# Two attention blocks and routed low-rank experts over token chunks

A Trainium2 kernel in raw Bass, and a series of changes to it. Each change is traced through the code, then its result is given.

The kernel walks four chunks of 512 tokens, each with eight passes of a first attention, four `hb` passes of a second attention, and two routed low-rank layers. Every operand given to `three` is held as a float32r high part and a low remainder, and `three` adds three products of them in PSUM, either in the four `ring` banks or in `att`. SP streams weight pieces through three `raw` buffers; ACT writes high parts and exponentials; Pool and the DVE write low parts, and the DVE does the softmax, the rotary terms and the sums. Each engine has its own instruction stream, and semaphores with cumulative counts, computed from the chunk and pass number, order one engine's writes before another's reads.

## The inputs

The reference program's inputs, by name, type and shape:

~~~text
x: float32 [64, 32, 512]
pos_BxS: int32 [64, 32]
itok_B_0_7: int32 [64]
mask_BxS_bf1: bool [64, 32]
L0_cond_wq: float32 [512, 4096]
L0_cond_wk: float32 [512, 1024]
L0_cond_wv: float32 [512, 1024]
L0_cond_wo: float32 [4096, 512]
L0_cond_aq: float32 [8, 512, 16]
L0_cond_bq: float32 [8, 16, 4096]
L0_cond_ak: float32 [8, 512, 16]
L0_cond_bk: float32 [8, 16, 1024]
L0_cond_av: float32 [8, 512, 16]
L0_cond_bv: float32 [8, 16, 1024]
L0_cond_ao: float32 [8, 4096, 16]
L0_cond_bo: float32 [8, 16, 512]
L0_attn_w_q: float32 [512, 512]
L0_attn_w_k: float32 [512, 512]
L0_attn_w_v: float32 [512, 512]
L0_attn_w_o: float32 [512, 512]
L0_cond2_W: float32 [512, 512]
L0_cond2_Wr: float32 [8, 512]
L0_cond2_A: float32 [8, 16, 512]
L0_cond2_B: float32 [8, 512, 16]
L0_ffn_W_base: float32 [512, 512]
L0_ffn_b_base: float32 [512]
L0_ffn_W_router: float32 [8, 512]
L0_ffn_A_stack: float32 [8, 16, 512]
L0_ffn_B_stack: float32 [8, 512, 16]
~~~

## The kernel

This version passes the check below. Parts that the changes do not touch are left out, as marked.

~~~python
from contextlib import ExitStack
import numpy as np
import concourse.bass as bass
from concourse import mybir
ALU = mybir.AluOpType
ACT = mybir.ActivationFunctionType
AX = mybir.AxisListType
F32 = mybir.dt.float32
F32R = mybir.dt.float32r
I32 = mybir.dt.int32
U8 = mybir.dt.uint8
B, T, DM = 64, 32, 512
TOKENS = B * T
P = 128
CT = 512
CHUNKS = TOKENS // CT
TILES = CT // P
KC = DM // P
KVH, GROUP, HD = 8, 4, 128
E, R = 8, 16
HEADS2, HD2 = 32, 16
THETA = 500000.0
LANG_BIAS, SCALING = 5.0, 2.0
FLT_MAX = 3.4028234663852886e38
PIECE = 5 * P
SLOTS = 11
RAWS = 3
CONTENTS = [13, 13, 13, 10, 10, 10, 10, 9, 10, 10, 10]
SLOT_BASE = [sum(CONTENTS[:s]) for s in range(SLOTS)]
LORA_A_SLOTS = [8, 9, 10]
WO_FIRST = {6: 0, 7: 0, 8: 1, 9: 1, 10: 1}
QKV2_FIRST = 8
OUT2_PIECES = [(3, 8), (4, 8), (5, 8), (7, 8)]
BO_PIECE = (6, 8)
ROUTED = [
# ... lines 36 to 38 left out
HEAD_ORDER = [8, 9, 10, 0, 1, 2, 3, 4, 5]
EPI_ORDER = [6, 7, 8, 9, 10]
MID_ORDER = [3, 4, 5, 6]
def _per_raw(n):
    return [len(range(r, n, RAWS)) for r in range(RAWS)]
RAW_HEAD, RAW_STEP, RAW_EPI, RAW_B, RAW_MID = map(_per_raw, (9, SLOTS, 5, 3, 4))
RAW_CHUNK = [8 * s + e + 4 * b + m + h
# ... lines 46 to 64 left out
PROJ = {"k": (0, 0), "v": (1, 0), "q0": (2, 0), "q1": (3, 0), "q2": (0, 1), "q3": (1, 1), "vT": (2, 1)}
WOUT = {"y0": (3, 0), "y1": (0, 0), "y2": (1, 0), "y3": (2, 0), "ho": (3, 1)}
N_LORA, N_PROJ, N_WO, N_ROUTE = [1, 1, 1, 0], [2, 2, 2, 1], [1, 1, 1, 2], [1, 1, 1, 0]
RING_CHUNK = [a + KVH * (b + w) + 1 + KC + 1 + 2 * r
              for a, b, w, r in zip(N_LORA, N_PROJ, N_WO, N_ROUTE)]
def ring_use(c, part, which, k=0):
    if part == "proj":
        b, at = PROJ[which]
        done = 0 if isinstance(k, int) and k == 0 else k - 1
        n = k * N_PROJ[b] + done * N_WO[b] + at + N_LORA[b]
    elif part == "wo":
        b, at = WOUT[which]
        n = (KVH if isinstance(k, int) and k == KVH else k + 1) * N_PROJ[b] + (k - 1) * N_WO[b] + at + N_LORA[b]
    elif part == "lora":
        b, n = which, 0
    else:
        b = which
        n = N_LORA[b] + KVH * (N_PROJ[b] + N_WO[b])
        if part != "bo":
            n = n + 1
            if part == "b":
                n = n + k
            else:
                n = n + KC
                if part == "route":
                    n = n + 1 + k * N_ROUTE[b]
    return b, n + c * RING_CHUNK[b]
C_FREQ, C_SIGN, C_EID, C_EVEN, C_ODD = range(5)
C_HM = 5
C_TIE = 13
C_E = 21
C_CAUSAL = 29
C_IDENT = 61
C_COLS = C_IDENT + P
# ... lines 99 to 114 left out
TWO_PI = 2 * np.pi
ROUND = 1.5 * 2.0 ** 23
PI_A = 6.28125
PI_B = float(np.float32(np.float32((TWO_PI - PI_A) * 2 ** 20).astype(np.int64) / 2 ** 20))
PI_C = float(np.float32(TWO_PI - PI_A - PI_B))
PI_IN = 3.1415925
N_TABLE = 16
N_ROUTING = 17
class Chain:
    def __init__(self, eng, sem, base):
        self.eng, self.sem, self.base, self.n = eng, sem, base, 0
    def then(self, ins):
        ins.then_inc(self.sem, 1)
        self.n += 1
        self.eng.wait_ge(self.sem, self.base + self.n)
def build(nc, xT, pos, idx, idx_tile, mask, bias, consts, stream, outT):
    with ExitStack() as ctx:
        def sb(name, shape, dt=F32):
            return ctx.enter_context(nc.sbuf_tensor(name, shape, dt))
        def sem(name):
            return ctx.enter_context(nc.semaphore(name))
# ... lines 136 to 173 left out
        ring = [ctx.enter_context(nc.psum_tensor(f"ring{b}", [P, CT], F32)) for b in range(4)]
        att = ctx.enter_context(nc.psum_tensor("att", [P, TILES, CT], F32))
# ... lines 176 to 195 left out
        QK = {"k": 0, "q0": 1, "q1": 2, "q2": 3, "q3": 4}
        def f(ap):
            return ap.bitcast(F32)
        def w_count(c, s, content):
            return c * CONTENTS[s] + (content + 1)
        def step_of(c, k):
            return c * KVH + k
        def soft(c, group):
            return c * 16 + group
        block = ctx.enter_context(nc.Block())
        @block.sync
        def _(sp):
            def load(c, part, j, slot, content, k=0):
                r, n = raw_use(c, part, j, k)
                sp.wait_ge(raw_free[r], n)
                src = stream[bass.ds(content + SLOT_BASE[slot], 1)].rearrange("o p n -> (o p) n")
                sp.dma_start(raw[r][:, :], src).then_inc(raw_full[r], 16)
            def load_head(c, part):
                for j, s in enumerate(HEAD_ORDER):
                    load(c, part, j, s, 0)
            sp.dma_start(cst[:, :], consts).then_inc(ld_const, 16)
            sp.dma_start(ffn_b[:, :], bias).then_inc(ld_const, 16)
            def load_chunk(c):
                sp.wait_ge(f_sum, c * KC)
                sp.dma_start(x_res[:, :, :].rearrange("p a t -> p (a t)"),
                             xT[bass.ds(c, 1)].rearrange("o p n -> (o p) n")).then_inc(ld_x, 16)
                for dst, src, s in ((idx_i, idx, ld_idx), (pos_i, pos, ld_pos)):
                    sp.dma_start(dst, src[bass.ds(c, 1)].rearrange("o p n -> (o p) n")).then_inc(s, 16)
                sp.dma_start(mask_u[:, :, :].rearrange("p a t -> p (a t)"),
                             mask[bass.ds(c, 1)].rearrange("o p n -> (o p) n")).then_inc(ld_mask, 16)
                sp.dma_start(idx_ti[:, :], idx_tile[bass.ds(c, 1)].rearrange("o p n -> (o p) n")).then_inc(ld_tile, 16)
# ... lines 227 to 229 left out
                def step(k):
                    for s in range(6):
                        load(c, "step", s, s, k + 1, k)
                    for s in range(6, SLOTS):
                        load(c, "step", s, s, k + WO_FIRST[s], k)
# ... lines 235 to 250 left out
        def _(pe):
            def three(out, w, x, start, stop):
                nc.tensor.matmul(out, w[0], x[0], start=start, stop=False)
                nc.tensor.matmul(out, w[1], x[0], start=False, stop=False)
                return nc.tensor.matmul(out, w[0], x[1], start=False, stop=stop)
            def w(s, a, n=P):
                return w_hi_t[s][:, a:a + n], w_lo_t[s][:, a:a + n]
            def open_bank(use):
                b, n = use
                pe.wait_ge(ring_free[b], n)
                return ring[b]
            def weights(c, s, content):
                pe.wait_ge(w_ok[s], w_count(c, s, content))
            def block_of(out, s, x, first=0, start=True, stop=True, n=KC):
                for a in range(n):
                    last = three(out, w(s, (first + a) * P), (x[0][:, a, :], x[1][:, a, :]),
                                 start and a == 0, stop and a == n - 1)
                return last
            def scores_and(kh, kl, count):
                for t in range(TILES):
                    cols = slice(t * P, (t + 1) * P)
                    last = three(att[:, t, :], (kh[:, cols], kl[:, cols]),
                                 (q_hi[:, :, cols], q_lo[:, :, cols]), True, True)
                last.then_inc(s_full, 1)
            def values(t):
                cols = slice(t * GROUP, (t + 1) * GROUP)
                return three(att[:, t, :], (v_hi[:, t, :], v_lo[:, t, :]),
                             (p_hi[:, cols, :, :], p_lo[:, cols, :, :]), True, True)
            def turn_v(use):
                out = open_bank(use)
                for t in range(TILES):
                    last = nc.tensor.transpose(out[:, t * P:(t + 1) * P], v_f[:, t * P:(t + 1) * P], ident)
                last.then_inc(ring_full[use[0]], 1)
            def wo_block(c, k, name):
                j = int(name[1]) if name != "ho" else 4
                s = 6 + j
                use = ring_use(c, "wo", name, k)
                out = open_bank(use)
                weights(c, s, k - 1 + WO_FIRST[s])
                block_of(out[:, :], s, (o_hi, o_lo)).then_inc(ring_full[use[0]], 1)
            def pv(c, k):
                pe.wait_ge(p_ok, soft(c, k) * 4)
                pe.wait_ge(s_evac, soft(c, k))
                b, n = ring_use(c, "proj", "vT", k - 1)
                pe.wait_ge(ring_free[b], n + 1)
                for t in range(TILES):
                    values(t).then_inc(pv_full, 1)
            pe.wait_ge(ld_const, 32)
            pe.wait_ge(zeroed, 2)
            with pe.Fori(0, CHUNKS) as c:
                pe.wait_ge(act_ok[0], c * 8 + KC)
                for j, s in enumerate(LORA_A_SLOTS):
                    use = ring_use(c, "lora", j)
                    out = open_bank(use)
                    weights(c, s, 0)
                    block_of(out[:, :], s, (act_hi[0], act_lo[0])).then_inc(ring_full[use[0]], 1)
                pe.wait_ge(h_ok, c * 6 + 3)
                def proj(k, name, slot, lora):
                    use = ring_use(c, "proj", name, k)
                    out = open_bank(use)
                    weights(c, slot, k)
                    block_of(out[:, :], slot, (act_hi[0], act_lo[0]), stop=False)
                    three(out[:, :], w(slot, KC * P), (h_hi[:, lora, :], h_lo[:, lora, :]),
                          False, True).then_inc(ring_full[use[0]], 1)
                def step(k, first=False):
# ... lines 316 to 323 left out
                    b, n = ring_use(c, "proj", "v", k)
                    pe.wait_ge(ring_free[b], n + 1)
                    turn_v(ring_use(c, "proj", "vT", k))
                    if not first:
# ... lines 328 to 330 left out
                    pe.wait_ge(qk_ok, step_of(c, k) * 5 + 5)
                    scores_and(k_hi, k_lo, None)
                    if not first:
                        wo_block(c, k, "y2")
                        wo_block(c, k, "y3")
                        wo_block(c, k, "ho")
                step(0, True)
                with pe.Fori(1, KVH) as k:
                    step(k)
                pv(c, KVH)
                pe.wait_ge(o_ok, (step_of(c, KVH)) * TILES)
                for name in WOUT:
                    wo_block(c, KVH, name)
                pe.wait_ge(h_ok, c * 6 + 4)
                s, content = BO_PIECE
                weights(c, s, content)
                for j in range(KC):
                    use = ring_use(c, "bo", j)
                    out = open_bank(use)
                    three(out[:, :], w(s, j * P), (h_hi[:, 0, :], h_lo[:, 0, :]), True, True)\
                        .then_inc(ring_full[use[0]], 1)
                with pe.Fori(0, KC) as hb:
                    pe.wait_ge(act_ok[1], c * 8 + KC)
                    for s in range(3):
                        use = ring_use(c, "b", s, hb)
                        out = open_bank(use)
                        weights(c, s, hb + QKV2_FIRST)
                        block_of(out[:, :], s, (act_hi[1], act_lo[1])).then_inc(ring_full[use[0]], 1)
                    b, n = ring_use(c, "b", 2, hb)
                    pe.wait_ge(ring_free[b], n + 1)
                    turn_v(ring_use(c, "b", 3, hb))
                    b, n = ring_use(c, "b", 1, hb)
                    pe.wait_ge(ring_free[b], n + 1)
                    quad = (c * KC + hb) * 2
                    for q in range(2):
                        pe.wait_ge(qx_ok, quad + q + 1)
                        if q:
                            pe.wait_ge(s_evac, soft(c, hb * 2 + 8 + q))
                        scores_and(k_hi, k_lo, None)
                    b, n = ring_use(c, "b", 3, hb)
                    pe.wait_ge(ring_free[b], n + 1)
                    for q in range(2):
                        pe.wait_ge(p_ok, soft(c, hb * 2 + 9 + q) * 4)
                        pe.wait_ge(s_evac, soft(c, hb * 2 + 10))
                        if q:
                            pe.wait_ge(o2_ok, (quad + q) * 2)
                        for t in range(TILES):
                            last = values(t)
                        last.then_inc(pv2_full, 1)
                    pe.wait_ge(o2_ok, (quad + 2) * 2)
                pe.wait_ge(o2_lo_ok, (c + 1) * KC)
                for j, (s, content) in enumerate(OUT2_PIECES):
                    use = ring_use(c, "out2", j)
                    out = open_bank(use)
                    weights(c, s, content)
                    block_of(out[:, :], s, (o_hi, o_lo)).then_inc(ring_full[use[0]], 1)
                for layer, ((sa, ca), pieces) in enumerate(ROUTED):
                    xh, xl = act_hi[layer], act_lo[layer]
                    pe.wait_ge(act_ok[layer], c * 8 + 8)
                    weights(c, sa, ca)
                    use = ring_use(c, "route", 0, layer)
                    out = open_bank(use)
                    for t in range(TILES):
                        cols = slice(t * P, (t + 1) * P)
                        for a in range(KC):
                            last = three(out[:, t * E:(t + 1) * E], (xh[:, a, cols], xl[:, a, cols]),
                                         w(sa, KC * P + a * E, E), a == 0, a == KC - 1)
                    last.then_inc(ring_full[use[0]], 1)
                    use = ring_use(c, "route", 1, layer)
                    out = open_bank(use)
# ... lines 401 to 407 left out
                    for t in range(TILES):
                        last = nc.tensor.transpose(out[:, t * P:(t + 1) * P],
                                                   gate_x[:, t, :, :].rearrange("p e r -> p (e r)"), ident)
                    last.then_inc(ring_full[use[0]], 1)
                    pe.wait_ge(h_ok, c * 6 + 5 + layer)
                    for j, (s, content) in enumerate(pieces):
# ... lines 414 to 416 left out
        def _(act):
            def copy(out, in_, scale=1.0):
                return nc.scalar.activation(out, in_, ACT.Copy, scale=scale)
            def split(c, part, j, slot, content, k=0):
                r, n = raw_use(c, part, j, k)
                act.wait_ge(raw_full[r], (n + 1) * 16)
                copy(w_hi_t[slot][:, :], raw[r][:, :]).then_inc(w_hi_ok[slot], 1)
            def split_head(c, part, which):
                for j, s in enumerate(HEAD_ORDER):
                    if s in which:
                        split(c, part, j, s, 0)
            def full(use):
                act.wait_ge(ring_full[use[0]], use[1] + 1)
                return ring[use[0]]
            def hidden(c, fill, at):
                act.wait_ge(h_f_ok, c * 6 + fill + 1)
                copy(h_hi[:, at, :], h_f[:, fill % 2, :]).then_inc(h_hi_ok, 1)
            def turned_v(use):
                out = full(use)
                copy(v_hi[:, :, :], out[:, :].rearrange("p (t d) -> p t d", t=TILES)).then_inc(v_hi_ok, 1)
            def scores_out(group, scale):
                act.wait_ge(s_full, group + 1)
                for b in range(4):
                    rows = slice(T * b, T * b + T)
                    src = att[rows, :, :].rearrange("p a (g t) -> p (a g) t", g=GROUP)[:, :, T * b:T * b + T]
                    last = copy(sT[rows, :, :], src, scale)
                last.then_inc(s_evac, 1)
            def exponent(group):
                act.wait_ge(smax, group * 8 + 4)
                nc.scalar.activation(sc[:, :, :], sc[:, :, :], ACT.Exp).then_inc(exp_ok, 1)
            def probs_hi(group):
                act.wait_ge(smax, group * 8 + 8)
                for b in range(4):
                    rows = slice(T * b, T * b + T)
                    last = copy(p_hi[rows, :, b, :], pT[rows, :, :])
                last.then_inc(p_hi_ok, 1)
            split_head(0, "prologue", HEAD_ORDER)
            act.wait_ge(ld_const, 32)
            act.wait_ge(zeroed, 2)
            with act.Fori(0, CHUNKS) as c:
                act.wait_ge(ld_x, (c + 1) * 16)
                for a in range(KC):
                    copy(act_hi[0][:, a, :], x_res[:, a, :]).then_inc(act_hi_ok[0], 1)
                act.wait_ge(table, c * N_TABLE + N_TABLE)
                nc.scalar.activation(sin_t[:, :], r_sin[:, 0, :], ACT.Sin, scale=cst[:, C_SIGN:C_SIGN + 1])\
                    .then_inc(trig_ok, 1)
                nc.scalar.activation(cos_t[:, :], r_sin[:, 1, :], ACT.Sin).then_inc(trig_ok, 1)
                for j in range(3):
                    hidden(c, j, j)
                def attention_out(k):
                    for t in range(TILES):
                        act.wait_ge(pv_full, step_of(c, k - 1) * TILES + t + 1)
                        copy(o_hi[:, :, t * P:(t + 1) * P],
                             att[:, t, :].rearrange("p (g n) -> p g n", g=GROUP)).then_inc(o_hi_ok, 1)
                def qk_out(k, name, dst):
                    act.wait_ge(rope_sum, step_of(c, k) * 5 + QK[name] + 1)
                    copy(dst, roped[:, QK[name] % 2, :]).then_inc(qk_hi_ok, 1)
                def step(k, first=False):
                    qk_out(k, "k", k_hi[:, :])
                    split(c, "step", 0, 0, k + 1, k)
                    use = ring_use(c, "proj", "v", k)
                    copy(v_f, full(use)[:, :]).then_inc(ring_free[use[0]], 1)
                    split(c, "step", 1, 1, k + 1, k)
                    qk_out(k, "q0", q_hi[:, 0, :])
                    split(c, "step", 2, 2, k + 1, k)
                    qk_out(k, "q1", q_hi[:, 1, :])
                    if not first:
                        attention_out(k)
                    split(c, "step", 3, 3, k + 1, k)
                    qk_out(k, "q2", q_hi[:, 2, :])
                    split(c, "step", 4, 4, k + 1, k)
                    qk_out(k, "q3", q_hi[:, 3, :])
                    turned_v(ring_use(c, "proj", "vT", k))
                    split(c, "step", 5, 5, k + 1, k)
                    for j, s in ((0, 6), (1, 7)):
                        if not first:
                            full(ring_use(c, "wo", f"y{j}", k))
                        split(c, "step", s, s, None, k)
                    group = soft(c, k)
                    scores_out(group, HD ** -0.5)
                    exponent(group)
                    for j, s in ((2, 8), (3, 9)):
                        if not first:
                            full(ring_use(c, "wo", f"y{j}", k))
                        split(c, "step", s, s, None, k)
                    probs_hi(group)
                    if not first:
                        full(ring_use(c, "wo", "ho", k))
                    split(c, "step", 10, 10, None, k)
                step(0, True)
# ... lines 507 to 509 left out
                for j, name in enumerate(WOUT):
                    full(ring_use(c, "wo", name, KVH))
                    split(c, "epi", j, EPI_ORDER[j], None)
                hidden(c, 3, 0)
                for j in range(KC):
                    act.wait_ge(y_sum, c * KC + j + 1)
                    copy(act_hi[1][:, j, :], y_acc[:, j, :]).then_inc(act_hi_ok[1], 1)
                with act.Fori(0, KC) as hb:
                    use = ring_use(c, "b", 0, hb)
                    copy(q2_f, full(use)[:, :]).then_inc(ring_free[use[0]], 1)
                    split(c, "b", 0, 0, None, hb)
                    act.wait_ge(ring_free[use[0]], use[1] + 1)
                    quad = (c * KC + hb) * 2
                    use = ring_use(c, "b", 1, hb)
                    copy(k_hi[:, :], full(use)[:, :]).then_inc(k2_hi_ok, 1)
                    split(c, "b", 1, 1, None, hb)
                    def spread(q):
                        for h in range(GROUP):
                            col = C_HM + GROUP * q + h
                            last = copy(q_hi[:, h, :], q2_f, cst[:, col:col + 1])
                        last.then_inc(qx_hi_ok, 1)
                    spread(0)
                    use = ring_use(c, "b", 2, hb)
                    copy(v_f, full(use)[:, :]).then_inc(ring_free[use[0]], 1)
                    split(c, "b", 2, 2, None, hb)
                    turned_v(ring_use(c, "b", 3, hb))
# ... lines 536 to 542 left out
                    for q in range(2):
# ... lines 544 to 546 left out
                        for j in range(2):
                            rows = slice(64 * q + 32 * j, 64 * q + 32 * j + 32)
                            src = att[rows, :, (2 * j + 1) * P:(2 * j + 2) * P]
                            copy(odd_f[rows, :].rearrange("p (a n) -> p a n", a=TILES), src,
                                 cst[rows, C_ODD:C_ODD + 1]).then_inc(odd_ok, 1)
                    act.wait_ge(o2_ok, (quad + 2) * 2)
                    copy(o_hi[:, bass.ds(hb, 1), :], o2_f.unsqueeze(1)).then_inc(o2_hi_ok, 1)
                for j in range(KC):
                    act.wait_ge(x_sum, c * KC + j + 1)
                    copy(act_hi[0][:, j, :], x_res[:, j, :]).then_inc(act_hi_ok[0], 1)
                for j, s in enumerate(MID_ORDER):
                    split(c, "mid", j, s, None)
                def routed(layer):
                    act.wait_ge(routing, (c * 2 + layer) * N_ROUTING + 12)
                    nc.scalar.activation(rs["e"][:, :], rs["d"][:, :], ACT.Exp).then_inc(route_exp, 1)
                    use = ring_use(c, "route", 2, layer)
                    copy(gate_t, full(use)[:, :]).then_inc(ring_free[use[0]], 1)
                    hidden(c, 4 + layer, 1 + layer)
                routed(0)
                for j in range(KC):
                    act.wait_ge(base_full, c * 8 + j + 1)
                    copy(act_hi[1][:, j, :], att[:, j, :]).then_inc(act_hi_ok[1], 1)
                split_head(c, "head", HEAD_ORDER[:5])
                routed(1)
# ... lines 571 to 573 left out
        def _(dve):
            tt, ts, stt = nc.vector.tensor_tensor, nc.vector.tensor_scalar, nc.vector.scalar_tensor_tensor
            def full(use):
                dve.wait_ge(ring_full[use[0]], use[1] + 1)
                return ring[use[0]]
            def softmax_first(group, masked):
                chain = Chain(dve, smax, group * 8)
                dve.wait_ge(s_evac, group + 1)
                nc.vector.transpose(sc[:, :, :], sT[:, :, :]).then_inc(smax, 1 if masked else 2)
                dve.wait_ge(smax, group * 8 + (1 if masked else 2))
                chain.n = 1 if masked else 2
                if masked:
                    s4 = sc[:, :, :].rearrange("p (a g) s -> p a g s", a=TILES)
                    chain.then(tt(s4, s4, mask_f[:, :, :].unsqueeze(2).to_broadcast([P, TILES, GROUP, T]), ALU.add))
                chain.then(nc.vector.tensor_reduce(s_max[:, :], sc[:, :, :], AX.X, ALU.max))
                tt(sc[:, :, :], sc[:, :, :], s_max[:, :].unsqueeze(2).to_broadcast([P, TILES * GROUP, T]),
                   ALU.subtract).then_inc(smax, 1)
            def softmax_second(group):
                chain = Chain(dve, smax, group * 8 + 4)
                dve.wait_ge(exp_ok, group + 1)
                chain.then(nc.vector.tensor_reduce(s_sum[:, :], sc[:, :, :], AX.X, ALU.add))
                chain.then(nc.vector.reciprocal(s_inv[:, :], s_sum[:, :]))
                chain.then(tt(sc[:, :, :], sc[:, :, :], s_inv[:, :].unsqueeze(2).to_broadcast([P, TILES * GROUP, T]),
                              ALU.mult))
                nc.vector.transpose(pT[:, :, :], sc[:, :, :]).then_inc(smax, 1)
            def own_hidden(c, fill, src, gate, freed):
                if fill >= 2:
                    dve.wait_ge(h_ok, c * 6 + fill - 1)
                ins = tt(h_f[:, fill % 2, :], src, gate, ALU.mult)
                ins.then_inc(h_f_ok, 1)
                if freed is not None:
                    dve.wait_ge(h_f_ok, c * 6 + fill + 1)
                    nc.vector.sem_inc(ring_free[freed], 1)
# ... lines 607 to 609 left out
            with dve.Fori(0, CHUNKS) as c:
                for a in range(KC):
                    dve.wait_ge(act_hi_ok[0], c * 8 + a + 1)
                    tt(act_lo[0][:, a, :], x_res[:, a, :], f(act_hi[0][:, a, :]), ALU.subtract).then_inc(act_ok[0], 1)
                chain = Chain(dve, table, c * N_TABLE)
                dve.wait_ge(ld_idx, (c + 1) * 16)
# ... lines 616 to 643 left out
                def rope(k, name):
# ... lines 645 to 656 left out
                    tt(r_sin[0:64, half, :], src[64:128, :], sin_t[0:64, :], ALU.mult).then_inc(rope_part, 1)
                    tt(r_sin[64:128, half, :], src[0:64, :], sin_t[64:128, :], ALU.mult).then_inc(ring_free[use[0]], 1)
                    dve.wait_ge(rope_part, at * 2 + 2)
                    dve.wait_ge(ring_free[use[0]], use[1] + 1)
                    tt(roped[:, half, :], r_cos[:, half, :], r_sin[:, half, :], ALU.add).then_inc(rope_sum, 1)
                def attention_lo(k):
                    for t in range(TILES):
                        dve.wait_ge(o_hi_ok, step_of(c, k - 1) * TILES + t + 1)
                        cols = slice(t * P, (t + 1) * P)
                        tt(o_lo[:, :, cols], att[:, t, :].rearrange("p (g n) -> p g n", g=GROUP),
                           f(o_hi[:, :, cols]), ALU.subtract).then_inc(o_ok, 1)
                def add_y(k, name):
                    j = 4 if name == "ho" else int(name[1])
                    use = ring_use(c, "wo", name, k)
                    src = full(use)
                    tt(y_acc[:, j, :], src[:, :], y_acc[:, j, :], ALU.add).then_inc(ring_free[use[0]], 1)
                def turned_v_lo(use, count):
                    dve.wait_ge(v_hi_ok, count)
                    src = ring[use[0]][:, :].rearrange("p (t d) -> p t d", t=TILES)
                    tt(v_lo[:, :, :], src, f(v_hi[:, :, :]), ALU.subtract).then_inc(ring_free[use[0]], 1)
                def step(k, first=False):
                    group = soft(c, k)
# ... lines 679 to 703 left out
                b, n = ring_use(c, "wo", "ho", KVH)
                dve.wait_ge(ring_free[b], n + 1)
                own_hidden(c, 3, y_acc[:, KC, :], own[:, :], None)
                for j in range(KC):
                    use = ring_use(c, "bo", j)
                    tt(y_acc[:, j, :], full(use)[:, :], y_acc[:, j, :], ALU.add).then_inc(ring_free[use[0]], 1)
                    dve.wait_ge(ring_free[use[0]], use[1] + 1)
                    nc.vector.sem_inc(y_sum, 1)
                with dve.Fori(0, KC) as hb:
                    quad = (c * KC + hb) * 2
                    use = ring_use(c, "b", 1, hb)
                    dve.wait_ge(k2_hi_ok, c * KC + hb + 1)
                    tt(k_lo[:, :], ring[use[0]][:, :], f(k_hi[:, :]), ALU.subtract).then_inc(ring_free[use[0]], 1)
                    def spread_lo(q):
                        dve.wait_ge(qx_hi_ok, quad + q + 1)
                        for h in range(GROUP):
                            col = C_HM + GROUP * q + h
                            last = stt(out=q_lo[:, h, :], in0=q2_f, scalar=cst[:, col:col + 1],
                                       in1=f(q_hi[:, h, :]), op0=ALU.mult, op1=ALU.subtract)
                        last.then_inc(qx_ok, 1)
                    spread_lo(0)
                    turned_v_lo(ring_use(c, "b", 3, hb), c * (KVH + KC) + hb + KVH + 1)
                    group = soft(c, hb * 2 + 8)
                    softmax_first(group, False)
                    spread_lo(1)
                    softmax_second(group)
                    softmax_first(group + 1, False)
                    def extract(q):
                        for j in range(2):
                            rows = slice(64 * q + 32 * j, 64 * q + 32 * j + 32)
                            dve.wait_ge(odd_ok, (quad + q) * 2 + j + 1)
                            stt(out=o2_f[rows, :].rearrange("p (a n) -> p a n", a=TILES),
                                in0=att[rows, :, 2 * j * P:(2 * j + 1) * P], scalar=cst[rows, C_EVEN:C_EVEN + 1],
                                in1=odd_f[rows, :].rearrange("p (a n) -> p a n", a=TILES),
                                op0=ALU.mult, op1=ALU.add).then_inc(o2_ok, 1)
                    dve.wait_ge(p_ok, group * 4 + 4)
                    softmax_second(group + 1)
                    dve.wait_ge(o2_lo_ok, c * KC + hb)
                    extract(0)
                    extract(1)
                for j in range(KC):
                    use = ring_use(c, "out2", j)
                    tt(x_res[:, j, :], full(use)[:, :], x_res[:, j, :], ALU.add).then_inc(ring_free[use[0]], 1)
                    dve.wait_ge(ring_free[use[0]], use[1] + 1)
                    nc.vector.sem_inc(x_sum, 1)
                def routed(layer):
                    chain = Chain(dve, routing, (c * 2 + layer) * N_ROUTING)
                    use = ring_use(c, "route", 0, layer)
                    src = full(use)[:, 0:TILES * E].rearrange("p (a e) -> p a e", a=TILES)
                    def wide(ap):
                        return ap[:, :].unsqueeze(2).to_broadcast([P, TILES, E])
                    tie = cst[:, C_TIE:C_TIE + E].unsqueeze(1).to_broadcast([P, TILES, E])
                    if layer == 0:
                        ins = stt(out=rt["l"][:, :, :], in0=lang[:, :, :], scalar=LANG_BIAS, in1=src,
                                  op0=ALU.mult, op1=ALU.add)
                    else:
                        ins = nc.vector.tensor_copy(rt["l"][:, :, :], src)
                    chain.then(ins)
                    nc.vector.sem_inc(ring_free[use[0]], 1)
                    def largest(logits, m, chosen):
                        chain.then(nc.vector.tensor_reduce(rs[m][:, :], logits[:, :, :], AX.X, ALU.max))
                        chain.then(tt(rt["eq"][:, :, :], logits[:, :, :], wide(rs[m]), ALU.is_equal))
                        chain.then(tt(rt["eq"][:, :, :], rt["eq"][:, :, :], tie, ALU.mult))
                        chain.then(nc.vector.tensor_reduce(rs["c"][:, :], rt["eq"][:, :, :], AX.X, ALU.max))
                        chain.then(tt(rt[chosen][:, :, :], tie, wide(rs["c"]), ALU.is_equal))
# ... lines 769 to 791 left out
                    b, n = ring_use(c, "route", 2, layer)
                    dve.wait_ge(ring_free[b], n + 1)
                    use = ring_use(c, "route", 1, layer)
                    own_hidden(c, 4 + layer, full(use)[:, :], gate_t, use[0])
                routed(0)
                for j in range(KC):
                    dve.wait_ge(act_hi_ok[1], c * 8 + KC + j + 1)
                    tt(act_lo[1][:, j, :], att[:, j, :], f(act_hi[1][:, j, :]), ALU.subtract).then_inc(act_ok[1], 1)
                routed(1)
                for j in range(KC):
# ... lines 802 to 804 left out
        @block.gpsimd
        def _(pool):
            def lo(out, whole, hi):
                return nc.gpsimd.tensor_tensor(out, whole, f(hi), ALU.subtract)
            def split(c, part, j, slot, content, k=0):
                r, n = raw_use(c, part, j, k)
                pool.wait_ge(w_hi_ok[slot], w_count(c, slot, content))
                lo(w_lo_t[slot][:, :], raw[r][:, :], w_hi_t[slot][:, :]).then_inc(w_ok[slot], 1)
                pool.wait_ge(w_ok[slot], w_count(c, slot, content))
                nc.gpsimd.sem_inc(raw_free[r], 1)
            def split_head(c, part, which, of):
                for j, s in enumerate(HEAD_ORDER):
                    if s in which:
                        split(c, part, j, s, CONTENTS[s] * of)
            def hidden(c, fill, at):
                pool.wait_ge(h_hi_ok, c * 6 + fill + 1)
                lo(h_lo[:, at, :], h_f[:, fill % 2, :], h_hi[:, at, :]).then_inc(h_ok, 1)
            def probs_lo(group):
                pool.wait_ge(p_hi_ok, group + 1)
                for b in range(4):
                    rows = slice(T * b, T * b + T)
                    lo(p_lo[rows, :, b, :], pT[rows, :, :], p_hi[rows, :, b, :]).then_inc(p_ok, 1)
                pool.wait_ge(p_ok, group * 4 + 4)
            split_head(0, "prologue", HEAD_ORDER, 0)
            pool.wait_ge(zeroed, 2)
            with pool.Fori(0, CHUNKS) as c:
                for j in range(3):
                    hidden(c, j, j)
                def step(k):
                    def qk_lo(name, dst, hi):
                        pool.wait_ge(qk_hi_ok, step_of(c, k) * 5 + QK[name] + 1)
                        lo(dst, roped[:, QK[name] % 2, :], hi).then_inc(qk_ok, 1)
                    qk_lo("k", k_lo[:, :], k_hi[:, :])
                    split(c, "step", 0, 0, k + 1, k)
                    split(c, "step", 1, 1, k + 1, k)
                    for g in range(GROUP):
                        qk_lo(f"q{g}", q_lo[:, g, :], q_hi[:, g, :])
                        split(c, "step", 2 + g, 2 + g, k + 1, k)
                    for s in (6, 7, 8, 9):
                        split(c, "step", s, s, k + WO_FIRST[s], k)
                    probs_lo(soft(c, k))
                    split(c, "step", 10, 10, k + WO_FIRST[10], k)
                step(0)
                with pool.Fori(1, KVH) as k:
                    step(k)
                for j, s in enumerate(EPI_ORDER):
                    split(c, "epi", j, s, KVH + WO_FIRST[s])
                hidden(c, 3, 0)
                for j in range(KC):
                    pool.wait_ge(act_hi_ok[1], c * 8 + j + 1)
                    lo(act_lo[1][:, j, :], y_acc[:, j, :], act_hi[1][:, j, :]).then_inc(act_ok[1], 1)
                with pool.Fori(0, KC) as hb:
                    for s in range(3):
                        split(c, "b", s, s, hb + QKV2_FIRST + 1, hb)
                    probs_lo(soft(c, hb * 2 + 8))
                    probs_lo(soft(c, hb * 2 + 9))
                    pool.wait_ge(o2_hi_ok, c * KC + hb + 1)
                    lo(o_lo[:, bass.ds(hb, 1), :], o2_f.unsqueeze(1), o_hi[:, bass.ds(hb, 1), :]).then_inc(o2_lo_ok, 1)
                for j in range(KC):
                    pool.wait_ge(act_hi_ok[0], c * 8 + KC + j + 1)
                    lo(act_lo[0][:, j, :], x_res[:, j, :], act_hi[0][:, j, :]).then_inc(act_ok[0], 1)
                for j, s in enumerate(MID_ORDER):
                    split(c, "mid", j, s, 9)
# ... lines 868 to 871 left out
def weight_stream(a):
    out = np.zeros((sum(CONTENTS), P, 5, P), np.float32)
    def put(slot, content, blocks, at=0):
        out[SLOT_BASE[slot] + content, :, at:at + len(blocks)] = np.transpose(blocks, (1, 0, 2))
    def rows(w, cols):
        return w[:, cols].reshape(-1, P, P)
    up = {n: a["L0_cond_b" + n].reshape(E * R, -1) for n in "qkvo"}
# ... lines 879 to 910 left out
    def over_partitions(v):
        return np.broadcast_to(v.reshape(CHUNKS, 1, CT), (CHUNKS, P, CT))
# ... lines 913 to 926 left out
def kernel(**inputs):
# ... lines 928 to 932 left out
    for name, v in layouts(a).items():
        v = np.ascontiguousarray(v)
        arrays[f"in_{name}"] = v
        args[name] = nc.dram_tensor(f"in_{name}", v.shape, mybir.dt.from_np(v.dtype), kind="ExternalInput").ap()
    args["outT"] = nc.dram_tensor("out_T", (CHUNKS, P, KC * CT), F32, kind="ExternalOutput").ap()
# ... lines 938 to 942 left out
~~~

## The check

Each version is built for the chip and then run in the instruction-level simulator with its race detector on. The run must end, and the outputs must be finite and agree with the reference within bounds. A version can fail by a data race (a PSUM bank conflict among them), a semaphore race, a deadlock, NaN or inf, wrong values, a read of memory that it has not written, or a refusal by the build. The simulator fills memory that was never written with NaN and refuses most reads of bytes that still belong to an earlier tile.

## Change 1, to the kernel above

~~~diff
--- before.py
+++ after.py
@@ -349,8 +349,8 @@
                     out = open_bank(use)
                     three(out[:, :], w(s, j * P), (h_hi[:, 0, :], h_lo[:, 0, :]), True, True)\
                         .then_inc(ring_full[use[0]], 1)
+                pe.wait_ge(act_ok[1], c * 8 + KC)
                 with pe.Fori(0, KC) as hb:
-                    pe.wait_ge(act_ok[1], c * 8 + KC)
                     for s in range(3):
                         use = ring_use(c, "b", s, hb)
                         out = open_bank(use)
~~~

The PE's wait for `act_ok[1]` to reach `c * 8 + KC` moves from the top of each `hb` pass to just before the `hb` loop. Two things are to be checked: whether `act_hi[1]` and `act_lo[1]` stay unchanged from that single wait until the last `hb` pass has read them, and whether the increments it awaits can all arrive with only the earlier PE work issued.

`act_ok[1]` rises by 8 per chunk: four times from Pool's `lo(act_lo[1][:, j, :], y_acc[:, j, :], ...)` and four times from the DVE after its `routed(0)`. Reaching `c * 8 + KC` therefore takes Pool's four of chunk c, and the count never falls. The next writes are ACT's copies from `att` into `act_hi[1]`, then the DVE's into `act_lo[1]`, which wait on `act_hi_ok[1]`. ACT first passes `act.wait_ge(x_sum, c * KC + j + 1)`. The DVE raises `x_sum` from the four `out2` banks, whose matmuls PE issues after the `hb` loop. The Trainium skill's TensorE page has matmuls complete in program order, so the last pass has read both buffers before either changes.

Pool's four increments need ACT's copies, those need `y_sum`, and the DVE raises `y_sum` from the four `bo` banks. PE issues the four `bo` products directly above the moved wait. At `hb` = 0 the wait precedes the same first matmul as it did inside the loop, so nothing it needs stands behind it.

Verdict: it passes the check.

Result: the version passed the check.

## Change 2, on top of change 1

~~~diff
--- before.py
+++ after.py
@@ -289,7 +289,7 @@
                 weights(c, s, k - 1 + WO_FIRST[s])
                 block_of(out[:, :], s, (o_hi, o_lo)).then_inc(ring_full[use[0]], 1)
             def pv(c, k):
-                pe.wait_ge(p_ok, soft(c, k) * 4)
+                pe.wait_ge(p_ok, soft(c, k))
                 pe.wait_ge(s_evac, soft(c, k))
                 b, n = ring_use(c, "proj", "vT", k - 1)
                 pe.wait_ge(ring_free[b], n + 1)
@@ -370,7 +370,7 @@
                     b, n = ring_use(c, "b", 3, hb)
                     pe.wait_ge(ring_free[b], n + 1)
                     for q in range(2):
-                        pe.wait_ge(p_ok, soft(c, hb * 2 + 9 + q) * 4)
+                        pe.wait_ge(p_ok, soft(c, hb * 2 + 9 + q))
                         pe.wait_ge(s_evac, soft(c, hb * 2 + 10))
                         if q:
                             pe.wait_ge(o2_ok, (quad + q) * 2)
@@ -736,7 +736,7 @@
                                 in0=att[rows, :, 2 * j * P:(2 * j + 1) * P], scalar=cst[rows, C_EVEN:C_EVEN + 1],
                                 in1=odd_f[rows, :].rearrange("p (a n) -> p a n", a=TILES),
                                 op0=ALU.mult, op1=ALU.add).then_inc(o2_ok, 1)
-                    dve.wait_ge(p_ok, group * 4 + 4)
+                    dve.wait_ge(p_ok, group + 1)
                     softmax_second(group + 1)
                     dve.wait_ge(o2_lo_ok, c * KC + hb)
                     extract(0)
@@ -823,8 +823,8 @@
                 pool.wait_ge(p_hi_ok, group + 1)
                 for b in range(4):
                     rows = slice(T * b, T * b + T)
-                    lo(p_lo[rows, :, b, :], pT[rows, :, :], p_hi[rows, :, b, :]).then_inc(p_ok, 1)
-                pool.wait_ge(p_ok, group * 4 + 4)
+                    last = lo(p_lo[rows, :, b, :], pT[rows, :, :], p_hi[rows, :, b, :])
+                last.then_inc(p_ok, 1)
             split_head(0, "prologue", HEAD_ORDER, 0)
             pool.wait_ge(zeroed, 2)
             with pool.Fori(0, CHUNKS) as c:
~~~

`probs_lo` now increments `p_ok` once per group, on its fourth subtraction, drops its closing wait, and the shown PE and DVE waits count one per group. Two things are to be checked: whether that increment implies that all four row blocks of `p_lo` are written before `values` reads them, and whether all four reads of `pT` end before `softmax_second` rewrites it.

Each Q7 core takes its instructions in order, and a Pool instruction completes only when all eight cores are done, so the fourth block's increment covers blocks 0 to 2. `p_ok` is then `group + 1` after a group, and `pv` waiting for `soft(c, k)` has groups up to k - 1 in `p_lo`. The DVE's `group + 1` likewise follows all four reads of `pT`. Both places hold.

The dropped `pool.wait_ge(p_ok, group * 4 + 4)` also separated Pool's own instructions. Each block spans 32 partitions, dealt to cores from its first partition: block 1 gives core 0 partitions 32 to 47. In `step` the next Pool subtraction is the split of slot 10 over 128 partitions, where core 2 has 32 to 47. The wait before it is `w_hi_ok[10]`, raised by an ACT copy.

The Trainium skill's GPSIMD page says consecutive Pool instructions are no barrier between cores. Core 2 has no share in block 1, so it can read partitions 32 to 47 while core 0 still reads them, an unsynchronised pair the race detector rejects.

Verdict: it fails with a data race.

Result: the version failed with a data race.

~~~text
RaceCondition: Serialization hazard (Pool instruction with Q7 core 0 reading SBUF partitions 32-47 then Pool instruction with Q7 core 2 reading SBUF partitions 32-47): the earlier instruction is Pool instruction #34 and engine Pool is only synchronized with Pool instructions through #32 when the current instruction issues; two Q7 cores both reading, or both writing, the same 16 SBUF partitions at the same time can corrupt data and hang the Pool engine (seen on trn2 hardware). Make the Pool engine wait for the earlier instruction's completion before it issues the current one.
Earlier instruction:
I-3295 :  PL TensorTensor out=[dt.float32r@p_lo_set+65568:[[2048, 32], [128, 16], [1, 32]]] in=[dt.float32@pT_set+16384:[[512, 32], [1, 512]], dt.float32@p_hi_set+65568:[[2048, 32], [128, 16], [1, 32]]] op=AluOpType.subtract 
Current instruction:
[cut]
~~~

## Change 3, on top of change 1

~~~diff
--- before.py
+++ after.py
@@ -289,7 +289,7 @@
                 weights(c, s, k - 1 + WO_FIRST[s])
                 block_of(out[:, :], s, (o_hi, o_lo)).then_inc(ring_full[use[0]], 1)
             def pv(c, k):
-                pe.wait_ge(p_ok, soft(c, k) * 4)
+                pe.wait_ge(p_ok, soft(c, k))
                 pe.wait_ge(s_evac, soft(c, k))
                 b, n = ring_use(c, "proj", "vT", k - 1)
                 pe.wait_ge(ring_free[b], n + 1)
@@ -370,7 +370,7 @@
                     b, n = ring_use(c, "b", 3, hb)
                     pe.wait_ge(ring_free[b], n + 1)
                     for q in range(2):
-                        pe.wait_ge(p_ok, soft(c, hb * 2 + 9 + q) * 4)
+                        pe.wait_ge(p_ok, soft(c, hb * 2 + 9 + q))
                         pe.wait_ge(s_evac, soft(c, hb * 2 + 10))
                         if q:
                             pe.wait_ge(o2_ok, (quad + q) * 2)
~~~

The PE's two waits on `p_ok`, in `pv` and in the `hb` loop, drop their factor of four, while `probs_lo` still increments `p_ok` four times per group. Two things are to be checked: whether `pv` reads `p_hi` and `p_lo` only after its group has fully written them, and whether `values` in the `hb` loop does so for each `q`.

`probs_lo` raises `p_ok` once per row block, so group 0 of chunk 0 owns counts 1 to 4. `attention_out(1)` on ACT waits for `pv_full` 1 to 4, which `pv(0, 1)` raises, and that call now waits for `soft(0, 1)`, which is 1. Its other two waits are `s_evac` at 1, raised by `scores_out(0)` before `probs_hi(0)` in ACT's `step`, and the `ring_free` count of the `vT` bank. `p_hi` is complete at count 1, because `probs_lo` first passes `pool.wait_ge(p_hi_ok, group + 1)`. `p_lo` is not: count 1 stands for rows 0 to 31 only. `values` reads `p_lo[:, cols, :, :]` over all 128 partitions, so its third product can read rows 32 to 63 while Pool is still writing them. That is the race.

In the first `hb` pass the waits are 9 and 10, while groups 8 and 9 own counts 33 to 36 and 37 to 40. This is a second fault of the same kind. PE runs all eight steps of the chunk before the `hb` loop, so `pv(0, 1)` meets the race first.

Verdict: it fails with a data race.

Result: the version failed with a data race.

~~~text
RaceCondition: Single-core race (core 0)
READ(p_lo) without proper synchronization with prior op WRITE(p_lo) which is Pool instruction #34, but this READ is only synchronized with Pool instructions through #33.
Prior Instruction I-3299 :  PL TensorTensor out=[dt.float32r@p_lo_set+65568:[[2048, 32], [128, 16], [1, 32]]] in=[dt.float32@pT_set+16384:[[512, 32], [1, 512]], dt.float32@p_hi_set+65568:[[2048, 32], [128, 16], [1, 32]]] op=AluOpType.subtract  update:S[p_ok]++1
Current Instruction I-708 :  PE Matmult out=[dt.float32@att_set:[[2048, 128], [1, 512]]] in=[dt.float32r@p_lo_set:[[2048, 128], [1, 512]], dt.float32r@v_hi_set:[[512, 128], [1, 128]]] start_tensor_calc=False stop_tensor_calc=True tile_size=(128, 128) tile_position=(0, 0)  update:S[pv_full]++1
~~~

## Change 4, on top of change 1

~~~diff
--- before.py
+++ after.py
@@ -370,7 +370,7 @@
                     b, n = ring_use(c, "b", 3, hb)
                     pe.wait_ge(ring_free[b], n + 1)
                     for q in range(2):
-                        pe.wait_ge(p_ok, soft(c, hb * 2 + 9 + q) * 4)
+                        pe.wait_ge(p_ok, soft(c, hb * 2 + 9 + q))
                         pe.wait_ge(s_evac, soft(c, hb * 2 + 10))
                         if q:
                             pe.wait_ge(o2_ok, (quad + q) * 2)
~~~

The PE's wait on `p_ok` in the `hb` loop drops its factor of four; `pv`, the DVE wait and the four increments of `probs_lo` stay as they were. Two things are to be checked: whether `values` for each `q` starts only after all four blocks of that group's `p_lo` are written, and whether the remaining PE waits order it after `probs_hi` of that group.

In chunk 0 at `hb` = 0, `values` reads group 8 for `q` = 0 and group 9 for `q` = 1. With four increments per group in `probs_lo`, group 8 owns `p_ok` counts 33 to 36 and group 9 counts 37 to 40. The new wait is `soft(c, hb * 2 + 9 + q)`, that is 9 and 10. PE has already passed `pv(c, KVH)`, whose wait of 8 * 4 = 32 stands, so both waits are met before Pool touches group 8.

For `q` = 0 two other waits remain: `ring_free` for the turned `v` bank, and `s_evac` at 10, raised by ACT's `scores_out(9)` when scores leave `att`. Neither counts a Pool subtraction. The matmul on `p_lo` can therefore start before even block 0 of group 8 is written, and the read races with Pool's write.

At the second place, `p_hi` reached PE through the same count, since `probs_lo` passes `pool.wait_ge(p_hi_ok, group + 1)` before its first block. A `p_ok` of 9 vouches for `probs_hi` of groups 0 to 2 only, so this wait no longer carries `p_hi` of group 8; whether `s_evac` at 10 does turns on where `probs_hi(8)` stands in the ACT lines left out.

Verdict: it fails with a data race.

Result: the version failed with a data race.

~~~text
RaceCondition: Single-core race (core 0)
READ(p_lo) without proper synchronization with prior op WRITE(p_lo) which is Pool instruction #191, but this READ is only synchronized with Pool instructions through #187.
Prior Instruction I-3492 :  PL TensorTensor wait:S[p_hi_ok]>=R[Pool_tmp_3489] out=[dt.float32r@p_lo_set:[[2048, 32], [128, 16], [1, 32]]] in=[dt.float32@pT_set:[[512, 32], [1, 512]], dt.float32@p_hi_set:[[2048, 32], [128, 16], [1, 32]]] op=AluOpType.subtract  update:S[p_ok]++1
Current Instruction I-1141 :  PE Matmult out=[dt.float32@att_set:[[2048, 128], [1, 512]]] in=[dt.float32r@p_lo_set:[[2048, 128], [1, 512]], dt.float32r@v_hi_set:[[512, 128], [1, 128]]] start_tensor_calc=False stop_tensor_calc=True tile_size=(128, 128) tile_position=(0, 0) 
~~~

## Change 5, on top of change 1

~~~diff
--- before.py
+++ after.py
@@ -289,7 +289,7 @@
                 weights(c, s, k - 1 + WO_FIRST[s])
                 block_of(out[:, :], s, (o_hi, o_lo)).then_inc(ring_full[use[0]], 1)
             def pv(c, k):
-                pe.wait_ge(p_ok, soft(c, k) * 4)
+                pe.wait_ge(p_ok, soft(c, k))
                 pe.wait_ge(s_evac, soft(c, k))
                 b, n = ring_use(c, "proj", "vT", k - 1)
                 pe.wait_ge(ring_free[b], n + 1)
@@ -370,7 +370,7 @@
                     b, n = ring_use(c, "b", 3, hb)
                     pe.wait_ge(ring_free[b], n + 1)
                     for q in range(2):
-                        pe.wait_ge(p_ok, soft(c, hb * 2 + 9 + q) * 4)
+                        pe.wait_ge(p_ok, soft(c, hb * 2 + 9 + q))
                         pe.wait_ge(s_evac, soft(c, hb * 2 + 10))
                         if q:
                             pe.wait_ge(o2_ok, (quad + q) * 2)
@@ -736,7 +736,7 @@
                                 in0=att[rows, :, 2 * j * P:(2 * j + 1) * P], scalar=cst[rows, C_EVEN:C_EVEN + 1],
                                 in1=odd_f[rows, :].rearrange("p (a n) -> p a n", a=TILES),
                                 op0=ALU.mult, op1=ALU.add).then_inc(o2_ok, 1)
-                    dve.wait_ge(p_ok, group * 4 + 4)
+                    dve.wait_ge(p_ok, group + 1)
                     softmax_second(group + 1)
                     dve.wait_ge(o2_lo_ok, c * KC + hb)
                     extract(0)
~~~

The PE's two waits on `p_ok` drop their factor of four and the DVE's becomes `group + 1`, while `probs_lo` still increments `p_ok` four times per group. Two things are to be checked: whether `values` reads `p_hi` and `p_lo` only once its group is complete, and whether `softmax_second(group + 1)` writes `pT` only after `probs_hi(group)` and `probs_lo(group)` have read it.

Pool still raises `p_ok` four times per group, so after group g the count is 4 * (g + 1). `pv(0, 1)`, whose four `pv_full` increments `attention_out(1)` awaits, reads group 0 and now waits for a count of 1. That count follows `p_hi_ok` at 1, so `p_hi` is whole, but it stands for one block of `p_lo`, rows 0 to 31. `values` takes all 128 partitions of `p_lo`. Blocks 1 to 3 may still be in flight on Pool, so the matmul that reads `p_lo` races with the write of rows 32 to 63.

The DVE's wait is a second fault. In chunk 0 at `hb` = 0, `group` is 8, its four reads of `pT` own counts 33 to 36, and the wait asks for 9, which is the first block of group 2. The transpose in `softmax_second(9)` can then overwrite `pT` under `probs_lo(8)`, and a count of 9 vouches for `probs_hi` only up to group 2.

PE runs `pv` for the eight steps before any `hb` pass, so the race on `p_lo` comes first.

Verdict: it fails with a data race.

Result: the version failed with a data race.

~~~text
RaceCondition: Single-core race (core 0)
READ(p_lo) without proper synchronization with prior op WRITE(p_lo) which is Pool instruction #34, but this READ is only synchronized with Pool instructions through #33.
Prior Instruction I-3295 :  PL TensorTensor out=[dt.float32r@p_lo_set+65568:[[2048, 32], [128, 16], [1, 32]]] in=[dt.float32@pT_set+16384:[[512, 32], [1, 512]], dt.float32@p_hi_set+65568:[[2048, 32], [128, 16], [1, 32]]] op=AluOpType.subtract  update:S[p_ok]++1
Current Instruction I-708 :  PE Matmult out=[dt.float32@att_set:[[2048, 128], [1, 512]]] in=[dt.float32r@p_lo_set:[[2048, 128], [1, 512]], dt.float32r@v_hi_set:[[512, 128], [1, 128]]] start_tensor_calc=False stop_tensor_calc=True tile_size=(128, 128) tile_position=(0, 0)  update:S[pv_full]++1
~~~

## Change 6, to the kernel above

~~~diff
--- before.py
+++ after.py
@@ -736,7 +736,7 @@
                                 in0=att[rows, :, 2 * j * P:(2 * j + 1) * P], scalar=cst[rows, C_EVEN:C_EVEN + 1],
                                 in1=odd_f[rows, :].rearrange("p (a n) -> p a n", a=TILES),
                                 op0=ALU.mult, op1=ALU.add).then_inc(o2_ok, 1)
-                    dve.wait_ge(p_ok, group * 4 + 4)
+                    dve.wait_ge(p_ok, group + 1)
                     softmax_second(group + 1)
                     dve.wait_ge(o2_lo_ok, c * KC + hb)
                     extract(0)
~~~

The DVE's wait on `p_ok` before `softmax_second(group + 1)` falls from `group * 4 + 4` to `group + 1`, and the four increments per group in `probs_lo` stay. Two things are to be checked: whether the transpose into `pT` follows all four reads of `pT` by `probs_lo(group)`, and whether it follows the copies from `pT` in `probs_hi(group)`.

In chunk 0 at `hb` = 0, `group` is 8. The four subtractions of `probs_lo(8)` read `pT` and own `p_ok` counts 33 to 36; the old wait asked for 36, the new one asks for 9. Before this loop the DVE waited in `full(use)` for the `bo` banks, which PE fills after `pv(c, KVH)` has waited for 8 * 4 = 32. The count is thus at least 32 already, and the new wait passes without any read of group 8.

`softmax_second(9)` then waits for `exp_ok` at 10. `exponent(9)` raises that after `smax` reaches 76 from `softmax_first(9)`, a chain of PE, ACT and DVE work. Its last line, `nc.vector.transpose(pT[:, :, :], sc[:, :, :])`, can run while Pool still subtracts from `pT`, or before block 0 begins. Write and read race.

At the second place, `probs_lo(8)` passes `pool.wait_ge(p_hi_ok, group + 1)`, so a count of 36 carried ACT's copies in `probs_hi(8)` too. A count of 9 reaches only group 2, so this wait no longer covers those copies; whether `exp_ok` at 10 does turns on where `probs_hi(8)` stands in the ACT lines left out.

Verdict: it fails with a data race.

Result: the version failed with a data race.

~~~text
RaceCondition: Single-core race (core 0)
WRITE(pT) without proper synchronization with prior op READ(pT) which is Pool instruction #191, but this WRITE is only synchronized with Pool instructions through #187.
Prior Instruction I-3492 :  PL TensorTensor wait:S[p_hi_ok]>=R[Pool_tmp_3489] out=[dt.float32r@p_lo_set:[[2048, 32], [128, 16], [1, 32]]] in=[dt.float32@pT_set:[[512, 32], [1, 512]], dt.float32@p_hi_set:[[2048, 32], [128, 16], [1, 32]]] op=AluOpType.subtract  update:S[p_ok]++1
Current Instruction I-2893 : DVE StreamTranspose wait:S[smax]>=R[DVE_tmp_2890] out=[dt.float32@pT_set:[[512, 128], [1, 512]]] in=[dt.float32@sc_set:[[512, 128], [1, 512]]]  update:S[smax]++1
~~~
